# A change to a kernel

A Trainium2 kernel in Tile. Each change is traced through the code before it is run; then its result is given, and at the end why.

## The inputs

The reference program's inputs, by name, type and shape:

~~~text
x: float32 [4, 512, 512]
ctx_2048: float32 [4, 64, 512]
itok_Sx4_0_63: int32 [512, 4]
g_xattn: float32 [2]
g_ffn: float32 [2]
L0_xattn_desc_router: float32 [64, 512]
L0_xattn_W_q: float32 [512, 512]
L0_xattn_b_q: float32 [512]
L0_ffn_gate_w: float32 [32, 512]
L0_ffn_bias: float32 [32]
L0_ffn_w_gate: float32 [32, 256, 512]
L0_ffn_w_up: float32 [32, 256, 512]
L0_ffn_w_down: float32 [32, 512, 256]
L0_ffn_sg: float32 [256, 512]
L0_ffn_su: float32 [256, 512]
L0_ffn_sd: float32 [512, 256]
L1_ffn_router_w: float32 [8, 512]
L1_ffn_gate_w: float32 [8, 512, 352]
L1_ffn_up_w: float32 [8, 512, 352]
L1_ffn_down_w: float32 [8, 352, 512]
L1_ffn_s_gate_w: float32 [512, 704]
L1_ffn_s_gate_b: float32 [704]
L1_ffn_s_up_w: float32 [512, 704]
L1_ffn_s_up_b: float32 [704]
L1_ffn_s_down_w: float32 [704, 512]
L1_ffn_s_down_b: float32 [512]
~~~

## The kernel

This version passes the check below. Parts that the changes do not touch are left out, as marked.

~~~python
import math
from contextlib import ExitStack
import concourse.bass as bass
import concourse.tile as tile
from concourse import mybir
from concourse._compat import with_exitstack
from concourse.masks import make_identity
F32 = mybir.dt.float32
I32 = mybir.dt.int32
AF = mybir.ActivationFunctionType
ALU = mybir.AluOpType
AX = mybir.AxisListType
PSUM = bass.MemoryType.PSUM
DRAM = bass.MemoryType.DRAM
P = 128
B, S, D = 4, 512, 512
T = B * S
NT = T // P
TB = S // P
DC = D // P
N = 64
KSET = 4
HEADS = 16
HD = D // HEADS
# ... lines 25 to 27 left out
HC = CAP - P
NT2 = 3 * E0 // 2
NSLOT = E0 * CAP
# ... lines 31 to 33 left out
NROW = 9
NYK = 6
NW = 3
WROW = 2 * DC * I1
GROUPS = [[TB * b + g for b in range(B)] for g in range(TB)]
EARLY = 2
PLACE = {t: (g, j) for g, ts in enumerate(GROUPS) for j, t in enumerate(ts)}
EPS = 1e-5
BIG = 3.0e38
SENT = -3.3e38
HIT = 3.3e38
EXP = [1.000000032258689, 0.4999999419164143, 0.16666430800008777, 0.041668004726484326,
       0.008374195651311374, 0.0013843606757282282]
ATANH = [2.0000000079251326, 0.6666631453227477, 0.4002491838338203, 0.2796046659571802,
         0.28179035143824765]
@with_exitstack
def flamingo_gated(
# ... lines 51 to 54 left out
    gate0T, bias0, wgu0, wd0, wsgu0, wsd0,
    gate1T, wgu1, wd1, wsg1, wsu1, wsd1, sgb1, sub1, sdb1,
    out,
):
    nc = tc.nc
    V, A, G, PE = nc.vector, nc.scalar, nc.gpsimd, nc.tensor
    const = ctx.enter_context(tc.tile_pool(name="const", bufs=1))
    dram = ctx.enter_context(tc.tile_pool(name="dram", bufs=1, space=DRAM))
    sm = ctx.enter_context(tc.tile_pool(name="sm", bufs=2))
    work = ctx.enter_context(tc.tile_pool(name="work", bufs=2))
    ps_t = ctx.enter_context(tc.tile_pool(name="ps_t", bufs=2, space=PSUM))
    ps = ctx.enter_context(tc.tile_pool(name="ps", bufs=2, space=PSUM))
    h_dram = dram.tile([T, D + E0], F32, name="h_dram")
    y_dram = dram.tile([NSLOT + P, D], F32, name="y_dram")
    cnt_dram = dram.tile([(NT + 1) * E0, P], F32, name="cnt_dram")
    h4_dram = dram.tile([T, D], F32, name="h4_dram")
    slot_dram = dram.tile([E1 * T, 2], F32, name="slot_dram")
    y4_dram = dram.tile([2 * T, D], F32, name="y4_dram")
    xs = [const.tile([P, D], F32, name=f"x{t}") for t in range(NT)]
    lnT = [const.tile([P, DC, S], F32, name=f"lnT{g}") for g in range(B)]
    descT_sb = const.tile([P, DC, N], F32, name="descT_sb")
    nc.sync.dma_start(out=descT_sb, in_=descT)
    wq_sb = []
    for ec in range(DC):
        wq = work.tile([P, D], F32, name=f"wq{ec}", tag="row", bufs=NROW)
        nc.sync.dma_start(out=wq, in_=w_q[ec * P : (ec + 1) * P, :])
        wq_sb.append(wq)
    itok_sb = const.tile([P, TB, KSET], I32, name="itok_sb")
    nc.sync.dma_start(out=itok_sb, in_=itok.rearrange("(s p) k -> p s k", p=P))
    bq_sb = const.tile([P, DC], F32, name="bq_sb")
    nc.sync.dma_start(out=bq_sb, in_=b_q)
    gx = const.tile([P, 2], F32, name="gx")
    nc.sync.dma_start(out=gx, in_=g_xattn.partition_broadcast(P))
    gf = const.tile([P, 2], F32, name="gf")
    nc.sync.dma_start(out=gf, in_=g_ffn.partition_broadcast(P))
    ctx_sb = const.tile([P, B // 2, D], F32, name="ctx_sb")
    gate0_sb = const.tile([P, DC, E0], F32, name="gate0_sb")
    bias0_sb = const.tile([P, E0], F32, name="bias0_sb")
    gate1_sb = const.tile([P, DC, E1], F32, name="gate1_sb")
# ... lines 94 to 107 left out
    ident = const.tile([P, P], F32, name="ident")
    make_identity(nc, ident)
    ones = const.tile([P, P], F32, name="ones")
    V.memset(ones, 1.0)
    tri = const.tile([P, P], F32, name="tri")
# ... lines 113 to 116 left out
    inv_n = const.tile([P, P], F32, name="inv_n")
    V.memset(inv_n, 1.0 / N)
    tokid = const.tile([P, NT], I32, name="tokid")
    G.iota(tokid, pattern=[[P, NT]], base=0, channel_multiplier=1)
    tok1 = const.tile([P, NT], F32, name="tok1")
    G.tensor_scalar(tok1, tokid, 1.0, None, ALU.add)
    scope12 = ExitStack()
    sm12 = scope12.enter_context(tc.tile_pool(name="sm12", bufs=1))
    tri1 = sm12.tile([P, P], F32, name="tri1")
    G.tensor_tensor(tri1, tri, ident, ALU.add)
    ident2 = sm12.tile([P, N], F32, name="ident2")
    G.tensor_tensor(ident2, ident[:, :N], ident[:, N:], ALU.add)
    iota_i = sm12.tile([P, N], I32, name="iota_i")
    G.iota(iota_i, pattern=[[1, N]], base=0, channel_multiplier=0)
    iota_f = sm12.tile([P, N], F32, name="iota_f")
    G.tensor_copy(iota_f, iota_i)
    NQ = NT2 // 3
    slot_no = const.tile([P, NQ, 3], F32, name="slot_no")
    for r in range(3):
        G.tensor_scalar(
            slot_no[:, :, r], tok1[:, 0:1].to_broadcast([P, NQ]), -1.0 + (P if r == 1 else 0), None, ALU.add
        )
    G.tensor_scalar(slot_no[HC:, :, 1], slot_no[HC:, :, 1], -float(HC), None, ALU.add)
    odd = const.tile([P, NQ, 3], F32, name="odd")
# ... lines 141 to 143 left out
    expert_i = sm12.tile([P, NQ, 3], I32, name="expert_i")
    G.iota(expert_i, pattern=[[2, NQ], [0, 3]], base=0, channel_multiplier=0)
    expert = const.tile([P, NQ, 3], F32, name="expert")
    G.tensor_copy(expert, expert_i)
    G.tensor_tensor(expert, expert, odd, ALU.add)
    neg4e = const.tile([P, NQ, 3], F32, name="neg4e")
    G.tensor_scalar(neg4e, expert, -float(P // E0), None, ALU.mult)
    zrow_i = sm12.tile([P, NQ, 2], I32, name="zrow_i")
    G.iota(zrow_i, pattern=[[-3 * P, NQ], [-2 * P, 2]], base=NSLOT, channel_multiplier=1)
    zrow = sm12.tile([P, NQ, 2], F32, name="zrow")
    G.tensor_copy(zrow, zrow_i)
    back = sm12.tile([P, NQ, 2], F32, name="back")
    G.memset(back, 0.0)
    G.memset(back[:, :, 1], float(CAP))
    wbuf = [const.tile([P, WROW + 3 * D], F32, name=f"wbuf{w}") for w in range(NW)]
    def rsqrt_near(y, w, a):
        q = w[1]
        V.tensor_scalar(y.bitcast(I32), a.bitcast(I32), -0.5, 1597463007.0, ALU.mult, ALU.add)
        V.tensor_tensor(w[0], y, y, ALU.mult)
        V.tensor_tensor(w[0], w[0], a, ALU.mult)
        V.tensor_scalar(q, w[0], 0.375, -1.25, ALU.mult, ALU.add)
        V.tensor_tensor(q, q, w[0], ALU.mult)
        V.scalar_tensor_tensor(y, q, 1.875, y, ALU.add, ALU.mult)
    def rsqrt(a, n, tag):
        y = sm.tile([P, n], F32, name=f"rs_{tag}", tag=f"rs_{n}")
        w = sm.tile([P, 2, n], F32, name=f"rw_{tag}", tag=f"rw_{n}")
        rsqrt_near(y, (w[:, 0], w[:, 1]), a)
        w = w[:, 0]
        V.tensor_tensor(w, y, y, ALU.mult)
        V.scalar_tensor_tensor(w, w, -0.5, a, ALU.mult, ALU.mult)
        V.scalar_tensor_tensor(y, w, 1.5, y, ALU.add, ALU.mult)
        return y
    def exp_parts(e, c, m, q):
        magic = 12582912.0
        V.tensor_scalar(c, c, -87.0, None, ALU.max)
        V.tensor_scalar(m, c, 1.4426950408889634, magic, ALU.mult, ALU.add)
        V.tensor_scalar(m, m, magic, None, ALU.subtract)
        V.scalar_tensor_tensor(c, m, -0.693359375, c, ALU.mult, ALU.add)
        V.scalar_tensor_tensor(c, m, 2.12194440e-4, c, ALU.mult, ALU.add)
        V.tensor_scalar(q, c, EXP[-1], None, ALU.mult)
        for a in EXP[-2::-1]:
            V.scalar_tensor_tensor(q, q, a, c, ALU.add, ALU.mult)
        V.tensor_scalar(c.bitcast(I32), m, 127.0, 8388608.0, ALU.add, ALU.mult)
        V.scalar_tensor_tensor(e, q, 1.0, c, ALU.add, ALU.mult)
    def exp_neg(e, a, n, tag):
        m = sm.tile([P, n], F32, name=f"em_{tag}", tag=f"em_{tag}")
        q = sm.tile([P, n], F32, name=f"eq_{tag}", tag=f"eq_{tag}")
        exp_parts(e, a, m, q)
    def normalize(dst, t, mv, rstd, j):
        V.tensor_scalar(dst, xs[t], mv[:, j, 0:1], rstd[:, j : j + 1], ALU.subtract, ALU.mult)
    def transposed(dst, src, name, part=slice(0, P)):
        pt = ps_t.tile([P, DC, P], F32, name=name, tag="pt")
        for c in range(DC):
            PE.transpose(pt[:, c, :], src[:, c * P : (c + 1) * P], ident)
        A.copy(dst, pt[:, :, part])
    def top_picks(s, k, width, v8, rep, mr):
        n = s.shape[1]
        for j in range(n):
            V.max(out=v8[:, j, :], in_=s[:, j, :width])
        V.tensor_copy(rep[:, :, :k], v8[:, :, :k])
        for j in range(n):
            V.match_replace(
                out=mr[:, j, :], in_to_replace=rep[:, j, :], in_values=s[:, j, :], imm_value=HIT
            )
    before = ExitStack()
    ENG = mybir.EngineType
    before.enter_context(tc.manual_schedule(engines={ENG.PE, ENG.DVE, ENG.Activation}))
    inv_sqrt_d = 1.0 / math.sqrt(D)
    NP = 2 * TB
    def tiles2(p):
        return [GROUPS[2 * p + a][k] for k in range(B) for a in range(2)]
    zero = work.tile([P, D], F32, name="zero", tag="row", bufs=NROW)
    G.memset(zero, 0.0)
    full = sm12.tile([E0, P], F32, name="full")
# ... lines 218 to 221 left out
    chain = sm12.tile([P, 7, NP * E0], F32, name="chain")
    flat = chain.rearrange("p a n -> p (a n)")
    itok_f = sm12.tile([P, TB, KSET], F32, name="itok_f")
    V.tensor_copy(itok_f, itok_sb)
    mask, bm = chain[:, 0, :].rearrange("p (g n) -> p g n", n=N), sm12.tile([P, TB, N], F32, name="bm")
    for g in range(TB):
        V.tensor_scalar(mask[:, g, :], iota_f, itok_f[:, g, 0:1], None, ALU.is_equal)
        for k in range(1, KSET):
            V.scalar_tensor_tensor(
                mask[:, g, :], iota_f, itok_f[:, g, k : k + 1], mask[:, g, :], ALU.is_equal, ALU.max
            )
    V.tensor_scalar(bm, mask, 1.0, BIG, ALU.subtract, ALU.mult)
    pm = ps.tile([P, D], F32, name="pm", tag="g")
    for ec in range(2):
# ... lines 236 to 240 left out
    pb = ps.tile([1, N], F32, name="pb", tag="u")
# ... lines 242 to 245 left out
    msum = sm12.tile([P, 1], F32, name="msum")
    mrow = work.tile([P, D], F32, name="mrow", tag="sg")
# ... lines 248 to 250 left out
    bq_desc = sm12.tile([1, N], F32, name="bq_desc")
    V.tensor_copy(bq_desc, pb)
    pmt = ps.tile([P, DC + 1, N], F32, name="pmt", tag="u")
# ... lines 254 to 256 left out
    mT = sm12.tile([P, DC, N], F32, name="mT")
# ... lines 258 to 262 left out
    s1 = sm12.tile([P, NP, N + 6], F32, name="s1")
    G.memset(s1[:, :, N:], SENT)
    v1, rep1 = [sm12.tile([P, NP, 8], F32, name=n) for n in ("v1", "rep1")]
    G.memset(rep1, SENT)
    PARTS = [[0], [1], [2, 3]]
    stats1, scores1, wa1, gates1 = {}, {}, {}, {}
    def tiles1(u):
        return [t for g in PARTS[u] for t in GROUPS[g]]
    def look1(u):
        n = len(tiles1(u))
        s6 = sm12.tile([P, n, 6], F32, name=f"s61_{u}", tag="s61")
        mv = stats1[u] = sm12.tile([P, n, 2], F32, name=f"mv1_{u}", tag=f"mv1_{u}")
        for j, t in enumerate(tiles1(u)):
            V.bn_stats(s6[:, j, :], xs[t])
            V.bn_aggr(mv[:, j, :], s6[:, j, :])
    def score1(p):
        pss = ps.tile([P, S], F32, name=f"pss{p}", tag="g")
# ... lines 280 to 285 left out
        sT = work.tile([P, S], F32, name=f"sT{p}", tag="sg")
        A.copy(sT, pss)
        scores1[p] = ps_t.tile([P, B, 2 * N], F32, name=f"pst{p}", tag="pt")
        for k in range(B):
            PE.transpose(scores1[p][:, k, :], sT[:, k * P : (k + 1) * P], ident)
    def pick1(u):
        na = len(PARTS[u])
        n = B * na
        a = sm12.tile([P, 5, n], F32, name=f"a1_{u}", tag="a1", bufs=2)
# ... lines 295 to 309 left out
        top_picks(s, 2, N, v, rep1[:, :n], mr)
        V.tensor_tensor(d, v[:, :, 1], v[:, :, 0], ALU.subtract)
        exp_parts(r, d, m, q)
        V.tensor_scalar(d, r, 1.0, None, ALU.add)
        V.reciprocal(d, d)
        V.tensor_scalar(d, d, gx[:, 0:1], None, ALU.mult)
        wa = wa1[u] = sm12.tile([P, n, N], F32, name=f"wa{u}", tag=f"wa{n}")
# ... lines 317 to 320 left out
    norms2 = [sm12.tile([P, 5, NP], F32, name=f"n2_{p}") for p in range(2)]
    def mix1(u):
# ... lines 323 to 325 left out
        pw = ps_t.tile([P, na, 2, P], F32, name=f"pw{u}", tag="pt")
# ... lines 327 to 330 left out
        wT = work.tile([P, 2, 2, P], F32, name=f"wT{u}", tag="xnT", bufs=3)
        A.copy(wT[:, :na], pw)
        def sums(kk, a):
            for r in range(2):
                k = 2 * kk + r
                j, i = B * a + k, 2 * k + off + a
                t = tiles1(u)[j]
                po = ps.tile([P, D], F32, name=f"po1_{t}", tag="ou"[(kk * na + a) % 2])
                h = slice(r * N, (r + 1) * N)
                PE.matmul(po, lhsT=wT[h, a, kk, :], rhs=ctx_sb[h, kk, :], start=True, stop=True)
                V.scalar_tensor_tensor(
                    xs[t], po, gates1[u][:, j : j + 1], xs[t], ALU.mult, ALU.add, accum_out=a5[:, 4, i : i + 1]
                )
        def means(c):
            V.tensor_scalar(a5[:, 0, c], a5[:, 4, c], -1.0 / D, None, ALU.mult)
        def squares(i):
            t = tiles2(p)[i]
            sq = work.tile([P, S], F32, name=f"sq{t}", tag="sg")
            A.activation(sq, xs[t], AF.Square, bias=a5[:, 0, i : i + 1], accum_out=a5[:, 1, i : i + 1])
        for h in range(na):
            for kk, a in [(h, 0), (h, 1)] if na == 2 else [(0, 0), (1, 0)]:
                sums(kk, a)
            yield
            some = range(4 * h, 4 * h + 4) if na == 2 else range(off, NP, 2)
            means(slice(some[0], some[-1] + 1, some[1] - some[0]))
            for i in some:
                squares(i)
            yield
    def cols(t):
        g, j = PLACE[t]
        return lnT[g][:, :, j * P : (j + 1) * P]
    def norm2(p):
        nm, ss, va, nb, _ = [norms2[p][:, j, :] for j in range(5)]
        V.tensor_scalar(va, ss, 1.0 / D, EPS, ALU.mult, ALU.add)
        rs = rsqrt(va, NP, f"b{p}")
        V.tensor_tensor(nb, nm, rs, ALU.mult)
        norms2[p] = rs, nb
    def turn2(p):
        rs, nb = norms2[p]
        for j, t in enumerate(tiles2(p)):
            h = work.tile([P, D], F32, name=f"h{t}", tag="row", bufs=NROW)
            V.tensor_scalar(h, xs[t], rs[:, j : j + 1], nb[:, j : j + 1], ALU.mult, ALU.add)
            nc.sync.dma_start(out=h_dram[t * P : (t + 1) * P, :D], in_=h)
            transposed(cols(t), h, f"pth{t}")
    lgs = {}
    def logits2(p):
        pl = ps.tile([P, S], F32, name=f"pl{p}", tag="u")
# ... lines 378 to 383 left out
        lT = work.tile([P, S], F32, name=f"lT{p}", tag="sg")
        A.copy(lT[: 2 * E0, :], pl[: 2 * E0, :])
        plt = ps_t.tile([P, B, 2 * E0], F32, name=f"plt{p}", tag="pt")
        for k in range(B):
            PE.transpose(plt[:, k, :], lT[: 2 * E0, k * P : (k + 1) * P], ident[: 2 * E0, : 2 * E0])
        lgs[p] = sm12.tile([P, NP * E0], F32, name=f"lg{p}", tag="lg", bufs=2)
        A.copy(lgs[p], plt.rearrange("p k e -> p (k e)"))
    s2 = sm12.tile([P, NP, E0 + 2], F32, name="s2")
    G.memset(s2[:, :, E0:], SENT)
    v2, rep2 = [sm12.tile([P, NP, 8], F32, name=n) for n in ("v2", "rep2")]
    G.memset(rep2, SENT)
    sel2 = sm12.tile([P, B, TB, E0], F32, name="sel2")
    rows2 = sm12.tile([P, B, TB, E0], F32, name="rows2")
    G.memset(rows2[:, :, 0, :], 0.0)
    def gate2(p):
# ... lines 399 to 426 left out
        if p == 0:
            V.tensor_copy(rows2[:, :, 1, :], sel2[:, :, 0, :])
            V.tensor_tensor(rows2[:, :, 2, :], sel2[:, :, 0, :], sel2[:, :, 1, :], ALU.add)
        else:
            V.tensor_tensor(rows2[:, :, 3, :], rows2[:, :, 2, :], sel2[:, :, 2, :], ALU.add)
        yield
        sc4 = sc.rearrange("p (k a) e -> p k a e", a=2)
        V.tensor_tensor(sc4, sc4, sel, ALU.mult)
        r = sm12.tile([P, NP], F32, name=f"r2_{p}", tag="r2")
# ... lines 436 to 438 left out
        wts = sm12.tile([P, B, 2, E0], F32, name=f"wts{p}", tag="wts")
# ... lines 440 to 445 left out
    def load_w0(w, wgu_d, wd_d):
        wgu = wbuf[w % NW][:, : 2 * DC * I0].rearrange("p (c i) -> p c i", c=DC)
        wd = wbuf[w % NW][:, 2 * DC * I0 :][:, : I0 // P * D].rearrange("p (c d) -> p c d", d=D)
        nc.sync.dma_start(out=wgu, in_=wgu_d)
        nc.sync.dma_start(out=wd, in_=wd_d)
        return wgu, wd
    lim = const.tile([P, 2], F32, name="lim")
# ... lines 453 to 456 left out
    def shared0(g, wgu, wd, early):
        it = work.tile([P, I0 // P, S], F32, name=f"it0s_{g}", tag="it")
        for ic in range(I0 // P):
            pg = ps.tile([P, S], F32, name=f"pg0s_{g}_{ic}", tag="g")
            pu = ps.tile([P, S], F32, name=f"pu0s_{g}_{ic}", tag="u")
# ... lines 462 to 467 left out
            sg = work.tile([P, 512], F32, name=f"sg0s_{g}_{ic}", tag="sg")
            A.activation(sg, pg, AF.Silu)
            if early:
                A.mul(it[:, ic, :], pu, gf[:, 0:1])
                G.tensor_tensor(it[:, ic, :], it[:, ic, :], sg, ALU.mult)
                G.tensor_scalar(it[:, ic, :], it[:, ic, :], lim[:, 0:1], lim[:, 1:2], ALU.min, ALU.max)
            else:
                V.scalar_tensor_tensor(it[:, ic, :], sg, gf[:, 0:1], pu, ALU.mult, ALU.mult)
                V.tensor_scalar(it[:, ic, :], it[:, ic, :], lim[:, 0:1], lim[:, 1:2], ALU.min, ALU.max)
            yield
        for j, t in enumerate(GROUPS[g]):
            po = ps.tile([P, D], F32, name=f"po0s_{t}", tag="o")
# ... lines 480 to 486 left out
            if early:
                A.copy(xs[t], po)
            else:
                V.tensor_tensor(xs[t], po, xs[t], ALU.add)
            if j % 2 == 1:
                yield
    def run(steps):
        for _ in steps:
            pass
# ... lines 496 to 501 left out
    next(mix[0])
    next(mix[0])
    score1(1)
    run(pick1(1))
    look1(2)
    next(mix[1])
    next(mix[1])
    pick = pick1(2)
    next(pick)
    norm2(0)
    turn2(0)
    run(pick)
    logits2(0)
    for _ in range(2):
        next(mix[2])
        next(mix[2])
    route0, route1 = gate2(0), gate2(1)
    early0, early1 = [shared0(g, *ws0, True) for g in range(EARLY)]
    next(early0)
    next(route0)
    norm2(1)
    next(early0)
    turn2(1)
    run(route0)
    logits2(1)
    run(early0)
    next(early1)
    next(early1)
    for _ in range(4):
        next(route1)
    upto = sm12.tile([P, B + 1, E0], F32, name="upto")
    G.memset(upto[:, 0, :], 0.0)
    row_sum = sm12.tile([P, B, E0], F32, name="row_sum")
    V.tensor_tensor(row_sum, rows2[:, :, 3, :], sel2[:, :, 3, :], ALU.add)
    for k in range(B):
        V.tensor_tensor(upto[:, k + 1, :], upto[:, k, :], row_sum[:, k, :], ALU.add)
    V.tensor_tensor(rows2, rows2, upto[:, :B, None, :].to_broadcast([P, B, TB, E0]), ALU.add)
    ptot = ps.tile([P, NT, E0], F32, name="ptot", tag="g")
    prior = rows2.rearrange("p k j e -> p (k j) e")
    PE.matmul(ptot[:, : NT - 1, :], lhsT=ones, rhs=prior[:, 1:, :], start=True, stop=True)
    PE.matmul(ptot[:, NT - 1, :], lhsT=ones, rhs=upto[:, B, :], start=True, stop=True)
    run(route1)
    pcnt = ps.tile([P, B, P], F32, name="pcnt", tag="u")
    for k in range(B):
        PE.matmul(pcnt[:, k, :], lhsT=sel2[:, k, :, :], rhs=tri1, start=True, stop=False)
        PE.matmul(pcnt[:, k, :], lhsT=rows2[:, k, :, :], rhs=ones, start=False, stop=True)
    counts = work.tile([P, B, P], F32, name="counts", tag="row", bufs=NROW)
    A.copy(counts, pcnt)
    nc.sync.dma_start(out=cnt_dram[: NT * E0, :].rearrange("(k p) t -> p k t", p=P), in_=counts)
    ppos = ps.tile([P, NT, E0], F32, name="ppos", tag="o")
    PE.matmul(ppos, lhsT=tri, rhs=sel2.rearrange("p k j e -> p (k j) e"), start=True, stop=False)
    PE.matmul(ppos, lhsT=ones, rhs=prior, start=False, stop=True)
    ended = flat[:, : NT * E0]
    in_tile = sm12.tile([P, 2, E0], F32, name="in_tile")
    for h in range(2):
        V.tensor_scalar(ended, ptot.rearrange("p t e -> p (t e)"), slot_no[:, 0, h : h + 1], None, ALU.is_le)
        V.tensor_reduce(in_tile[:, h, :], ended.rearrange("p (t e) -> p e t", e=E0), AX.X, ALU.add)
    lookf = sm12.tile([P, NQ, 3], F32, name="lookf")
    for r, h, s_, p_ in ((0, 0, 0, slice(0, P)), (2, 0, 1, slice(0, P)), (1, 1, 0, slice(0, HC)), (1, 1, 1, slice(HC, P))):
        V.scalar_tensor_tensor(
            lookf[p_, :, r], in_tile[p_, h, s_::2], float(E0), expert[p_, :, r], ALU.mult, ALU.add
        )
    look2 = const.tile([P, NT2], I32, name="look2")
    V.tensor_copy(look2, lookf.rearrange("p q r -> p (q r)"))
    tok2 = const.tile([P, NT2], F32, name="tok2")
    V.scalar_tensor_tensor(
        tok2, lookf.rearrange("p q r -> p (q r)"), float(P // E0), neg4e.rearrange("p q r -> p (q r)"),
        ALU.mult, ALU.add,
    )
    slots2 = slot_no.rearrange("p q r -> p (q r)")
    get2 = const.tile([P, NT2], I32, name="get2")
    rows_of = const.tile([P, NT, 8], I32, name="rows_of")
    key2, kept2 = [
        chain[:, j : j + 2, :].rearrange("p a n -> p (a n)").rearrange("p (t e) -> p t e", e=E0) for j in (2, 4)
    ]
    back_, zrow_ = [
        v.rearrange("p q s -> p (q s)")[:, None, :].to_broadcast([P, NT, E0]) for v in (back, zrow)
    ]
    V.scalar_tensor_tensor(key2, ppos, float(P), back_, ALU.is_ge, ALU.mult)
    V.tensor_tensor(key2, key2, ppos, ALU.subtract)
    V.scalar_tensor_tensor(
        kept2, ppos, float(CAP), sel2.rearrange("p k j e -> p (k j) e"), ALU.is_lt, ALU.mult
    )
    V.tensor_tensor(key2, key2, zrow_, ALU.add)
    V.tensor_tensor(key2, key2, kept2, ALU.mult)
    run(early1)
    before.close()
    by_hand = ExitStack()
    by_hand.enter_context(tc.manual_schedule(engines={ENG.PE, ENG.DVE}))
    loop = ExitStack()
    loop.enter_context(tc.manual_schedule(engines={ENG.Pool}))
    weights, rows0, xbTs, sgs, its = {}, {}, {}, {}, {}
    def parts0(i):
        q, r = divmod(i, 3)
        if r == 1:
            return [(slice(0, HC), 2 * q), (slice(HC, P), 2 * q + 1)]
        return [(slice(0, P), 2 * q + r // 2)]
    def weights0(i):
        for _, e in parts0(i):
            if e not in weights:
                weights[e] = load_w0(1 + e, wgu0[e], wd0[e])
    FIND = [range(0, 2), range(2, 4)] + [range(i, i + 4) for i in range(4, NT2, 4)]
    found = {}
    def find0(k):
        found[k] = work.tile([P, 4, P], F32, name=f"found{k}", tag="xn")
        for j, i in enumerate(FIND[k]):
            G.indirect_dma_start(
                out=found[k][:, j, :],
                out_offset=None,
                in_=cnt_dram[:, :],
                in_offset=bass.IndirectOffsetOnAxis(ap=look2[:, i : i + 1], axis=0),
                bounds_check=(NT + 1) * E0 - 1,
                oob_is_err=False,
            )
            yield
    def count0(k):
        c, n, f = slice(FIND[k][0], FIND[k][-1] + 1), len(FIND[k]), found.pop(k)
        V.tensor_tensor(f[:, :n], f[:, :n], slots2[:, c, None].to_broadcast([P, n, P]), ALU.is_le)
        tok = tok2[:, c]
        ct = sm.tile([P, 4], F32, name=f"ct{k}", tag="ct")
        V.tensor_reduce(ct[:, :n], f[:, :n], AX.X, ALU.add)
        V.tensor_tensor(tok, tok, ct[:, :n], ALU.add)
        V.tensor_scalar(get2[:, c], tok, float(T - 1), None, ALU.min)
    def get0(i):
        rows0[i] = work.tile([P, D + E0], F32, name=f"xb{i}", tag="row", bufs=NROW)
        G.indirect_dma_start(
            out=rows0[i],
            out_offset=None,
            in_=h_dram[:, :],
            in_offset=bass.IndirectOffsetOnAxis(ap=get2[:, i : i + 1], axis=0),
            bounds_check=T - 1,
            oob_is_err=False,
        )
    def in0(i):
        xbTs[i] = work.tile([P, DC, P], F32, name=f"xbT{i}", tag="xnT", bufs=3)
        transposed(xbTs[i], rows0[i], f"ptb{i}")
    def up0(i):
        xbT, xb = xbTs.pop(i), rows0.pop(i)
        gu = ps.tile([P, 2 * I0], F32, name=f"gu{i}", tag="g")
        for c in range(DC):
            for p_, e in parts0(i):
                PE.matmul(
                    gu[p_, :], lhsT=xbT[:, c, p_], rhs=weights[e][0][:, c, :],
                    start=(c == 0), stop=(c == DC - 1),
                )
        sg = work.tile([P, 512], F32, name=f"sgb{i}", tag="sg")
        A.activation(sg[:, :I0], gu[:, :I0], AF.Silu)
        for p_, e in parts0(i):
            V.scalar_tensor_tensor(
                sg[p_, :I0], gu[p_, I0:], xb[p_, D + e : D + e + 1], sg[p_, :I0], ALU.mult, ALU.mult
            )
        sgs[i] = sg
    def turn0(i):
        pt = ps.tile([P, I0 // P, P], F32, name=f"ptj{i}", tag="u")
        sg = sgs.pop(i)
        for ic in range(I0 // P):
            PE.transpose(pt[:, ic, :], sg[:, ic * P : (ic + 1) * P], ident)
        its[i] = work.tile([P, I0 // P, P], F32, name=f"itb{i}", tag="it")
        A.copy(its[i], pt)
    def down0(i):
        it = its.pop(i)
        po = ps.tile([P, D], F32, name=f"pob{i}", tag="o")
        for ic in range(I0 // P):
            for p_, e in parts0(i):
                PE.matmul(
                    po[p_, :], lhsT=it[:, ic, p_], rhs=weights[e][1][:, ic, :],
                    start=(ic == 0), stop=(ic == I0 // P - 1),
                )
        y = work.tile([P, D], F32, name=f"y{i}", tag="row", bufs=NROW)
        V.tensor_copy(y, po)
        return y
    def mean3(b):
        pmn = ps.tile([P, D], F32, name=f"pmn{b}", tag="o")
        h = slice(b % 2 * N, (b % 2 + 1) * N)
        PE.matmul(pmn, lhsT=inv_n[h, :], rhs=ctx_sb[h, b // 2, :], start=True, stop=True)
        for t in range(b * TB, (b + 1) * TB):
            n = N if t % TB == TB - 1 else P
            V.scalar_tensor_tensor(xs[t][:n, :], pmn[:n, :], gx[:n, 1:2], xs[t][:n, :], ALU.mult, ALU.add)
    for i in range(3):
        weights0(i)
    for k in range(2):
        run(find0(k))
    count0(0)
    get0(0)
    get0(1)
    count0(1)
    get0(2)
    get0(3)
    run(find0(2))
    k2 = sm12.tile([P, NT, 8], F32, name="k2")
    for t in range(NT):
        V.max(out=k2[:, t, :], in_=key2[:, t, :])
    V.tensor_scalar(rows_of, k2, -1.0, zrow[:, 0, 0:1], ALU.mult, ALU.add)
    in0(0)
    up0(0)
    in0(1)
    turn0(0)
    for i in range(NT2):
        if i + 1 < NT2:
            up0(i + 1)
        if i + 2 < NT2:
            in0(i + 2)
        k = i // 4 + 2
        if i % 4 == 0 and k < len(FIND):
            count0(k)
            find = find0(k + 1) if k + 1 < len(FIND) else iter(())
        if i + 4 < NT2:
            get0(i + 4)
        next(find, None)
        y = down0(i)
        if i + 3 < NT2:
            weights0(i + 3)
        nc.sync.dma_start(out=y_dram[i * P : (i + 1) * P, :], in_=y)
        if i < B:
            mean3(i)
        if i + 1 < NT2:
            turn0(i + 1)
    ws0 = load_w0(1 + E0, wsgu0, wsd0)
    scope12.close()
    c4 = ctx.enter_context(tc.tile_pool(name="c4", bufs=1))
    def views4(w):
        wgu = wbuf[w % NW][:, :WROW].rearrange("p (a c i) -> p a c i", a=2, c=DC)
        return wgu, wbuf[w % NW][:, WROW:].rearrange("p (c d) -> p c d", d=D)
    chunks = [(0, P), (P, P), (2 * P, I1 - 2 * P)]
    def load_shared4(u, w):
        wgu, wd = views4(w)
        nc.sync.dma_start(out=wgu[:, 0], in_=wsg1[u])
        nc.sync.dma_start(out=wgu[:, 1], in_=wsu1[u])
        wd_d = wsd1[u]
        nc.sync.dma_start(out=wd[:, 0:2, :], in_=wd_d[0 : 2 * P, :].rearrange("(c p) d -> p c d", p=P))
        nc.sync.dma_start(out=wd[: I1 - 2 * P, 2, :], in_=wd_d[2 * P :, :])
        if u == 0:
            nc.sync.dma_start(out=wd[I1 - 2 * P : I1 - 2 * P + 1, 2, :], in_=sdb1[None, :])
    W4 = 2 + E0
    sm4 = ctx.enter_context(tc.tile_pool(name="sm4", bufs=2))
    s4 = c4.tile([P, TB, E1 + 6], F32, name="s4")
    v84 = c4.tile([P, TB, 8], F32, name="v84")
    mr4 = c4.tile([P, TB, E1 + 6], F32, name="mr4")
    rep4 = c4.tile([P, TB, 8], F32, name="rep4")
    sel4 = c4.tile([P, TB, E1], F32, name="sel4")
    G.memset(s4[:, :, E1:], SENT)
    G.memset(rep4, SENT)
    total4 = c4.tile([P, E1], F32, name="total4")
    G.memset(total4, 0.0)
    base_i = c4.tile([P, E1], I32, name="base_i")
    G.iota(base_i, pattern=[[-T, E1]], base=E1 * T, channel_multiplier=0)
    base4 = c4.tile([P, E1], F32, name="base4")
    G.tensor_copy(base4, base_i)
    ent = c4.tile([P, NT, 2, 2], F32, name="ent")
    ent_i = c4.tile([P, NT, 2], I32, name="ent_i")
    for k in range(2):
        G.iota(
            ent_i[:, :, k].rearrange("p (g j) -> p g j", g=B), pattern=[[P, B], [TB * P, TB]], base=1 + k * T,
            channel_multiplier=1,
        )
    G.tensor_copy(ent[:, :, :, 0], ent_i)
    cmask = c4.tile([P, N], F32, name="cmask")
    for h in range(2):
        G.affine_select(
            out=cmask[h * N : (h + 1) * N, :], in_=ones[h * N : (h + 1) * N, :N], compare_op=ALU.is_ge,
            fill=0.0, base=0, pattern=[[-1, N]], channel_multiplier=1,
        )
    tile_i = c4.tile([P, NT4], I32, name="tile_i")
    G.iota(tile_i, pattern=[[1, NT4]], base=0, channel_multiplier=0)
    loop.close()
    stats4 = {}
    def sums4(g, *js):
        if g not in stats4:
            stats4[g] = [sm4.tile([P, TB, n], F32, name=f"{a}4_{g}", tag=f"{a}4") for a, n in (("s6", 6), ("mv", 2))]
        s6, mv = stats4[g]
        for j in js:
            t = GROUPS[g][j]
            for k in range(K0):
                yk = c4.tile([P, D], F32, name=f"yk{t}_{k}", tag="yk", bufs=NYK)
                G.indirect_dma_start(
                    out=yk,
                    out_offset=None,
                    in_=y_dram[:, :],
                    in_offset=bass.IndirectOffsetOnAxis(ap=rows_of[:, t, k : k + 1], axis=0),
                    bounds_check=NSLOT + P - 1,
                    oob_is_err=False,
                )
                V.tensor_tensor(xs[t], xs[t], yk, ALU.add)
            if g < B - 1:
                look4(g, j)
    def look4(g, j):
        s6, mv = stats4[g]
        V.bn_stats(s6[:, j, :], xs[GROUPS[g][j]])
        V.bn_aggr(mv[:, j, :], s6[:, j, :])
    def rstd4(g, tag):
        a = sm4.tile([P, TB], F32, name=f"va4_{g}{tag}", tag="va4")
        V.tensor_scalar(a, stats4[g][1][:, :, 1], EPS, None, ALU.add)
        return rsqrt(a, TB, f"ln4_{g}{tag}")
    rows4n = {}
    def norm4(g):
        mv, rstd = stats4[g][1], rstd4(g, "d")
        for j, t in enumerate(GROUPS[g]):
            rows4n[t] = work.tile([P, D], F32, name=f"xn4_{t}", tag="row", bufs=NROW)
            normalize(rows4n[t], t, mv, rstd, j)
            A.dma_start(out=h4_dram[t * P : (t + 1) * P, :], in_=rows4n[t])
    def turn_in4(g):
        for t in GROUPS[g]:
            transposed(cols(t), rows4n.pop(t), f"pt4_{t}")
    def logits4(g):
        pl = ps.tile([P, TB, E1], F32, name=f"pl4_{g}", tag="u")
        for j, t in enumerate(GROUPS[g]):
            for c in range(DC):
                PE.matmul(
                    pl[:, j, :], lhsT=cols(t)[:, c, :], rhs=gate1_sb[:, c, :],
                    start=(c == 0), stop=(c == DC - 1),
                )
        def take():
            V.tensor_copy(s4[:, :, :E1], pl)
            for j in range(TB):
                V.max(out=v84[:, j, :], in_=s4[:, j, :E1])
            V.tensor_copy(rep4[:, :, :2], v84[:, :, :2])
            for j in range(TB):
                V.match_replace(
                    out=mr4[:, j, :], in_to_replace=rep4[:, j, :], in_values=s4[:, j, :], imm_value=HIT
                )
            V.tensor_scalar(sel4, mr4[:, :, :E1], HIT, None, ALU.is_equal)
        return take
    def places4(g):
        pc = ps.tile([P, 2, TB, E1], F32, name=f"pc4_{g}", tag="u")
        for k, w_ in enumerate((ones, tri)):
            PE.matmul(pc[:, k], lhsT=w_, rhs=sel4, start=True, stop=True)
        return pc[:, 0], pc[:, 1]
    def route4(g, ptot, pp):
        pos = sm4.tile([P, TB, E1], F32, name=f"pos4_{g}", tag="pos4")
        for j in range(TB):
            V.tensor_tensor(pos[:, j, :], total4, pp[:, j, :], ALU.add)
            V.tensor_tensor(total4, total4, ptot[:, j, :], ALU.add)
        key = sm4.tile([P, TB, E1], F32, name=f"key4_{g}", tag="key4")
        V.scalar_tensor_tensor(
            key, pos, -1.0, base4[:, None, :].to_broadcast([P, TB, E1]), ALU.mult, ALU.add
        )
        V.tensor_tensor(key, key, sel4, ALU.mult)
        k8 = sm4.tile([P, TB, 8], F32, name=f"k84_{g}", tag="k84")
        for j in range(TB):
            V.max(out=k8[:, j, :], in_=key[:, j, :])
        slot = sm4.tile([P, TB, 2], I32, name=f"slot4_{g}", tag="slot4")
        V.tensor_scalar(slot, k8[:, :, 0:2], -1.0, float(E1 * T), ALU.mult, ALU.add)
        p = sm4.tile([P, TB, E1], F32, name=f"p4_{g}", tag="p4")
        a = sm4.tile([P, TB, E1], F32, name=f"a4_{g}", tag="a4")
        V.tensor_tensor(a, s4[:, :, :E1], v84[:, :, 0:1].to_broadcast([P, TB, E1]), ALU.subtract)
        exp_neg(p.rearrange("p t e -> p (t e)"), a.rearrange("p t e -> p (t e)"), TB * E1, "d")
        V.tensor_tensor(p, p, sel4, ALU.mult)
        r = sm4.tile([P, TB], F32, name=f"r4_{g}", tag="r4")
        V.tensor_reduce(r, p, AX.X, ALU.add)
        V.reciprocal(r, r)
        V.tensor_scalar(r, r, gf[:, 1:2], None, ALU.mult)
        V.tensor_tensor(p, p, r[:, :, None].to_broadcast([P, TB, E1]), ALU.mult)
        for k in range(2):
            V.tensor_tensor(a, key, k8[:, :, k : k + 1].to_broadcast([P, TB, E1]), ALU.is_equal)
            V.tensor_tensor(a, a, p, ALU.mult)
            V.tensor_reduce(ent[:, g * TB : (g + 1) * TB, k, 1], a, AX.X, ALU.add)
        for j in range(TB):
            for k in range(2):
                i = G.indirect_dma_start(
                    out=slot_dram[:, :],
                    out_offset=bass.IndirectOffsetOnAxis(ap=slot[:, j, k : k + 1], axis=0),
                    in_=ent[:, g * TB + j, k, :],
                    in_offset=None,
                    bounds_check=E1 * T - 1,
                    oob_is_err=False,
                )
                tc.declare_no_dep(i.ins, group="slot4", reason="slots are distinct")
                tc.add_to_no_dep_group("slot4", i.ins)
    load_shared4(0, W4)
    cneg = c4.tile([P, N], F32, name="cneg")
    V.tensor_scalar(cneg, cmask, 1.0, 10000.0, ALU.subtract, ALU.mult)
    inv_sqrt_hd = 1.0 / math.sqrt(HD)
    def keys3(b):
        kb = c4.tile([P, DC, 4, N], F32, name=f"kb{b}", tag="kb", bufs=2)
        vb = c4.tile([P, HEADS // 2, 2, HD], F32, name=f"vb{b}", tag="vb", bufs=2)
        nc.sync.dma_start(out=kb, in_=kblk[b])
        nc.sync.dma_start(out=vb, in_=vblk[b])
        return kb, vb
    def stage3(pair):
        bs = (2 * pair, 2 * pair + 1)
        kbs, vbs = zip(*[keys3(b) for b in bs])
        last = GROUPS[B - 1][2 * pair : 2 * pair + 2]
        mv, rstd = stats4[B - 1][1], stats3[0]
        qs = []
        for j, t in enumerate(last):
            q = work.tile([P, D], F32, name=f"q{t}", tag="xn")
            normalize(q, t, mv, rstd, 2 * pair + j)
            qs.append(q)
        yield
        qT2 = work.tile([P, 2, DC, N], F32, name=f"qT{pair}", tag="xnT", bufs=3)
        qTs = [qT2[:, j] for j in range(2)]
        for qT, q, t in zip(qTs, qs, last):
            transposed(qT, q, f"ptq{t}", part=slice(P - N, P))
        yield
        at = lnT[B - 1][:, 0:2, :].rearrange("p c (h k) -> p (c h) k", k=N)
        aT = lnT[B - 1][:, 2:4, :].rearrange("p c (r m) -> p (c r) m", m=P)
        pqs = []
        for half in range(2):
            pq = ps.tile([P, 8, N], F32, name=f"pq{pair}_{half}", tag="g")
            for j, b in enumerate(bs):
                for cc in range(2):
                    c = 2 * half + cc
                    PE.matmul(
                        pq[j * N : (j + 1) * N, 4 * cc : 4 * cc + 4, :],
                        lhsT=qTs[j][:, c, :], rhs=kbs[j][:, c, :, :], start=True, stop=True,
                    )
            pqs.append(pq)
        yield
        for half, pq in enumerate(pqs):
            V.scalar_tensor_tensor(
                at[:, 8 * half : 8 * half + 8, :], pq, inv_sqrt_hd,
                cmask[:, None, :].to_broadcast([P, 8, N]), ALU.mult, ALU.mult,
            )
        V.tensor_tensor(at, at, cneg[:, None, :].to_broadcast([P, HEADS, N]), ALU.add)
        mx = sm.tile([P, HEADS], F32, name=f"mx{pair}", tag="mx")
        V.tensor_reduce(mx, at, AX.X, ALU.max)
        V.tensor_tensor(at, at, mx[:, :, None].to_broadcast([P, HEADS, N]), ALU.subtract)
        A.activation(at, at, AF.Exp)
        yield
        V.tensor_reduce(mx, at, AX.X, ALU.add)
        V.reciprocal(mx, mx)
        V.tensor_tensor(at, at, mx[:, :, None].to_broadcast([P, HEADS, N]), ALU.mult)
        yield
        for half in range(2):
            pt = ps_t.tile([P, 4, P], F32, name=f"pta{pair}_{half}", tag="pt")
            for r in range(4):
                h0 = 8 * half + 2 * r
                PE.transpose(pt[:, r, :], at[:, h0 : h0 + 2, :].rearrange("p h k -> p (h k)"), ident)
            A.copy(aT[:, 4 * half : 4 * half + 4, :], pt)
        pas = []
        for j, b in enumerate(bs):
            pa = ps.tile([P, D], F32, name=f"pa{b}", tag="o")
            for r in range(HEADS // 2):
                PE.matmul(
                    pa[N:P, r * 2 * HD : (r + 1) * 2 * HD],
                    lhsT=aT[:, r, j * N : (j + 1) * N], rhs=vbs[j][:, r, :, :], start=True, stop=True,
                )
            pas.append(pa)
        yield
        for t, pa in zip(last, pas):
            V.scalar_tensor_tensor(xs[t][N:, :], pa[N:, :], gx[N:, 1:2], xs[t][N:, :], ALU.mult, ALU.add)
        yield
    gb_sb = c4.tile([P, 2, 3], F32, name="gb_sb")
    ub_sb = c4.tile([P, 2, 3], F32, name="ub_sb")
    nc.sync.dma_start(out=gb_sb, in_=sgb1)
    nc.sync.dma_start(out=ub_sb, in_=sub1)
    def shared4(u, w, g):
        wgu, wd = views4(w)
        it = work.tile([P, 3, S], F32, name=f"it1_{u}_{g}", tag="it")
        extra = 1 if u == 0 else 0
        if extra:
            G.memset(it[I1 - 2 * P : I1 - 2 * P + 1, 2, :], 1.0)
        for ic, (i0, ni) in enumerate(chunks):
            pg = ps.tile([P, S], F32, name=f"pg1_{u}_{g}_{ic}", tag="g")
            pu = ps.tile([P, S], F32, name=f"pu1_{u}_{g}_{ic}", tag="u")
            for a, p_ in enumerate((pg, pu)):
                for c in range(DC):
                    PE.matmul(
                        p_[:ni, :], lhsT=wgu[:, a, c, i0 : i0 + ni], rhs=lnT[g][:, c, :],
                        start=(c == 0), stop=(c == DC - 1),
                    )
            yield
            sg = work.tile([P, S], F32, name=f"sg1_{u}_{g}_{ic}", tag="sg")
            A.activation(sg[:ni, :], pg[:ni, :], AF.Silu, bias=gb_sb[:ni, u, ic : ic + 1])
            V.scalar_tensor_tensor(
                it[:ni, ic, :], pu[:ni, :], ub_sb[:ni, u, ic : ic + 1], sg[:ni, :], ALU.add, ALU.mult
            )
            yield
        for j, t in enumerate(GROUPS[g]):
            po = ps.tile([P, D], F32, name=f"po1_{u}_{t}", tag="o")
            for ic, (_, ni) in enumerate(chunks):
                k = ni + (extra if ic == 2 else 0)
                PE.matmul(
                    po, lhsT=it[:k, ic, j * P : (j + 1) * P], rhs=wd[:k, ic, :],
                    start=(ic == 0), stop=(ic == 2),
                )
            V.scalar_tensor_tensor(xs[t], po, gf[:, 1:2], xs[t], ALU.mult, ALU.add)
            if u == 1:
                nc.sync.dma_start(out=out[t * P : (t + 1) * P, :], in_=xs[t])
            yield
    stats3 = []
    d0, d1, d2, d3 = dense = [shared4(0, W4, g) for g in range(B)]
    att0, att1 = [stage3(pair) for pair in range(2)]
    def step(gen, n=1):
        for _ in range(n):
            next(gen)
    late2, late3 = [shared0(g, *ws0, False) for g in (2, 3)]
    run(late2)
    sums4(0, 0, 1)
    step(late3)
    sums4(0, 2)
    step(late3)
    step(late3)
    sums4(0, 3)
    step(late3)
    norm4(0)
    turn_in4(0)
    step(d0, 2)
    sums4(1, 0)
    step(d0, 2)
    sums4(1, 1)
    step(d0, 2)
    sums4(1, 2)
    step(d0, 2)
    sums4(1, 3)
    step(d0, 2)
    norm4(1)
    take = logits4(0)
    turn_in4(1)
    take()
    step(d1, 2)
    sums4(3, 0)
    counts = places4(0)
    step(d1, 2)
    sums4(3, 1)
    route4(0, *counts)
    step(d1, 2)
    sums4(3, 2)
    step(d1, 2)
    sums4(3, 3)
    step(d1, 2)
    for j in range(TB):
        look4(3, j)
    stats3.append(rstd4(3, "c"))
    take = logits4(1)
    step(att0)
    step(att1)
    step(att0)
    take()
    step(att1)
    step(att0)
    step(att1)
    counts = places4(1)
    step(att0, 2)
# ... lines 1036 to 1064 left out
    plan = c4.tile([P, 2, E1], F32, name="plan")
    magic = 12582912.0
    ntl, first = plan[:, 0, :], plan[:, 1, :]
    V.tensor_scalar(ntl, total4, 1.0 / P, 0.5 - 1.0 / (2 * P), ALU.mult, ALU.add)
    V.tensor_scalar(ntl, ntl, magic, magic, ALU.add, ALU.subtract)
    V.memset(first, 0.0)
    for e in range(1, E1):
        V.tensor_tensor(first[:, e : e + 1], first[:, e - 1 : e], ntl[:, e - 1 : e], ALU.add)
    eid = c4.tile([P, NT4], F32, name="eid")
    same = c4.tile([P, NT4], F32, name="same")
    tile_f = c4.tile([P, NT4], F32, name="tile_f")
    tile_c = c4.tile([P, NT4], F32, name="tile_c")
    V.tensor_copy(tile_f, tile_i)
    V.tensor_copy(tile_c, tile_i)
    part_f = c4.tile([P, 1], F32, name="part_f")
# ... lines 1080 to 1087 left out
    column, more = tile_f, c4.tile([P, NT4], F32, name="more")
# ... lines 1089 to 1091 left out
    pick4 = c4.tile([P, NT4], F32, name="pick4")
    V.tensor_scalar(pick4, column, part_f, None, ALU.is_equal)
    step(d2, 5)
    tab4 = c4.tile([P, P, 2], F32, name="tab4")
    nc.sync.dma_start(out=tab4, in_=slot_dram.rearrange("(c p) k -> c p k", p=P))
    pslot = ps.tile([P, 2, NT4], F32, name="pslot", tag="u")
    for k in range(2):
        PE.matmul(pslot[:, k, :], lhsT=tab4[:, :, k], rhs=pick4, start=True, stop=True)
    slots = c4.tile([P, 2, NT4], F32, name="slots")
    V.tensor_copy(slots, pslot)
    gat4 = c4.tile([P, NT4], I32, name="gat4")
    put4 = c4.tile([P, NT4], I32, name="put4")
    gatf, putf = column, pick4
    V.tensor_scalar(gatf, slots[:, 0, :], 1.0, 1.0, ALU.max, ALU.subtract)
    V.tensor_scalar(putf, gatf, float(T), -float(T), ALU.is_ge, ALU.mult)
    V.tensor_tensor(gat4, gatf, putf, ALU.add)
    V.tensor_scalar(putf, slots[:, 0, :], 0.0, float(4 * T), ALU.is_equal, ALU.mult)
    V.scalar_tensor_tensor(put4, slots[:, 0, :], -1.0, putf, ALU.add, ALU.add)
    wrow = c4.tile([P, NT4], I32, name="wrow")
    V.scalar_tensor_tensor(wrow, same, float(4 * E1 * P), eid, ALU.mult, ALU.add)
    run(d2)
    def gather(out_, src, idx, n):
        G.indirect_dma_start(
            out=out_,
            out_offset=None,
            in_=src[:, :],
            in_offset=bass.IndirectOffsetOnAxis(ap=idx, axis=0),
            bounds_check=n - 1,
            oob_is_err=False,
        )
    xrs, xrTs, sgs, its = {}, {}, {}, {}
    def weights4(i):
        wgu, wd = views4(W4 + 1 + i)
        gather(wgu.rearrange("p a c i -> p (a c i)"), wgu1, wrow[:, i : i + 1], E1 * P)
        gather(wd.rearrange("p c d -> p (c d)"), wd1, wrow[:, i : i + 1], E1 * P)
    def rows4(i):
        xrs[i] = work.tile([P, D], F32, name=f"xr{i}", tag="row", bufs=NROW)
        gather(xrs[i], h4_dram, gat4[:, i : i + 1], T)
    def in4(i):
        xrTs[i] = work.tile([P, DC, P], F32, name=f"xrT{i}", tag="xnT", bufs=3)
        transposed(xrTs[i], xrs.pop(i), f"ptr{i}")
    def up4(i):
        (wgu, _), xbT = views4(W4 + 1 + i), xrTs.pop(i)
        pg = ps.tile([P, I1], F32, name=f"pgr{i}", tag="g")
        pu = ps.tile([P, I1], F32, name=f"pur{i}", tag="u")
        for a, p_ in enumerate((pg, pu)):
            for c in range(DC):
                PE.matmul(p_, lhsT=xbT[:, c, :], rhs=wgu[:, a, c, :], start=(c == 0), stop=(c == DC - 1))
        sg = work.tile([P, 512], F32, name=f"sgr{i}", tag="sg")
        A.activation(sg[:, :I1], pg, AF.Silu)
        V.scalar_tensor_tensor(sg[:, :I1], pu, slots[:, 1, i : i + 1], sg[:, :I1], ALU.mult, ALU.mult)
        sgs[i] = sg
    def turn4(i):
        pt = ps_t.tile([P, 3, P], F32, name=f"pti{i}", tag="pt")
        it = work.tile([P, 3, P], F32, name=f"itr{i}", tag="it")
        sg = sgs.pop(i)
        for ic, (i0, ni) in enumerate(chunks):
            PE.transpose(pt[:ni, ic, :], sg[:, i0 : i0 + ni], ident)
        A.copy(it[:, 0:2, :], pt[:, 0:2, :])
        A.copy(it[: I1 - 2 * P, 2, :], pt[: I1 - 2 * P, 2, :])
        its[i] = it
    def down4(i):
        (_, wd), it = views4(W4 + 1 + i), its.pop(i)
        po = ps.tile([P, D], F32, name=f"por{i}", tag="o")
        for ic, (i0, ni) in enumerate(chunks):
            PE.matmul(po, lhsT=it[:ni, ic, :], rhs=wd[:ni, ic, :], start=(ic == 0), stop=(ic == 2))
        yr = work.tile([P, D], F32, name=f"yr{i}", tag="row", bufs=NROW)
# ... lines 1159 to 1178 left out
    for i in range(NT4):
# ... lines 1180 to 1188 left out
        if i + 1 < NT4:
            turn4(i + 1)
    by_hand.close()
    load_shared4(1, W4 + 1 + NT4)
    for t in [t for ts in GROUPS for t in ts]:
        for k in range(2):
            yr = work.tile([P, D], F32, name=f"y4_{t}_{k}", tag="row", bufs=NROW)
# ... lines 1196 to 1200 left out
def _host_layout(i):
    import numpy as np
    def k_major(w):
        w = np.asarray(w)
        *lead, k, m = w.shape
        w = w.reshape(*lead, k // P, P, m)
        return np.ascontiguousarray(np.moveaxis(w, -3, -2))
    def t(w):
        return np.swapaxes(np.asarray(w), -1, -2)
    def halves(w):
        w = np.asarray(w)
        return np.moveaxis(w.reshape(w.shape[0], 2, I1), 1, 0)
    def beside(g, u):
        return np.concatenate([t(g), t(u)], axis=-1)
    def by_chunk(v):
        v = np.pad(np.asarray(v).reshape(2, I1), ((0, 0), (0, 3 * P - I1)))
        return np.ascontiguousarray(v.reshape(2, 3, P).transpose(2, 0, 1))
    c = np.ascontiguousarray
    ctxs = np.asarray(i["ctx_2048"])
    kblk = np.zeros((B, 4, HD, DC, 4, N), ctxs.dtype)
    vblk = np.zeros((B, 2, N, HEADS // 2, 2, HD), ctxs.dtype)
    for j in range(4):
        kblk[:, j, :, :, j] = ctxs.reshape(B, N, DC, 4, HD)[:, :, :, j].transpose(0, 3, 2, 1)
    for j in range(2):
        vblk[:, j, :, :, j] = ctxs.reshape(B, N, HEADS // 2, 2, HD)[:, :, :, j]
    kblk = kblk.reshape(B, P, DC, 4, N)
    vblk = vblk.reshape(B, P, HEADS // 2, 2, HD)
    return {
        "x": c(np.asarray(i["x"]).reshape(T, D)),
# ... lines 1230 to 1254 left out
        "wsd1": c(np.asarray(i["L1_ffn_s_down_w"]).reshape(2, I1, D)),
        "sgb1": by_chunk(i["L1_ffn_s_gate_b"]),
        "sub1": by_chunk(i["L1_ffn_s_up_b"]),
        "sdb1": c(np.asarray(i["L1_ffn_s_down_b"])),
    }
def kernel(**inputs):
# ... lines 1261 to 1264 left out
    for name, a in _host_layout(inputs).items():
        arrays[f"in_{name}_dram"] = a
        args.append(
            nc.dram_tensor(f"in_{name}_dram", a.shape, mybir.dt.from_np(a.dtype), kind="ExternalInput").ap()
        )
    args.append(nc.dram_tensor("out_0_dram", (T, D), F32, kind="ExternalOutput").ap())
# ... lines 1271 to 1275 left out
~~~

## The check

Each version is built for the chip and then run in the instruction-level simulator with its race detector on. The run must end, and the outputs must be finite and agree with the reference within bounds. A version can fail by a data race, a semaphore race, a deadlock, NaN or inf, wrong values, a read of memory that it has not written, or a refusal by the build. The simulator fills memory that was never written with NaN and refuses most reads of bytes that still belong to an earlier tile. Tile gives a tile its slot at its first write; tiles of one tag take their slots in the order in which the code first writes them, while other ready work may be reordered; a deadlock over slots is found when the kernel is built.

## Change 1, to the kernel above

~~~diff
--- before.py
+++ after.py
@@ -587,7 +587,7 @@
     run(early1)
     before.close()
     by_hand = ExitStack()
-    by_hand.enter_context(tc.manual_schedule(engines={ENG.PE, ENG.DVE}))
+    by_hand.enter_context(tc.manual_schedule(engines={ENG.PE, ENG.DVE, ENG.SP}))
     loop = ExitStack()
     loop.enter_context(tc.manual_schedule(engines={ENG.Pool}))
     weights, rows0, xbTs, sgs, its = {}, {}, {}, {}, {}
~~~

### Trace

1. The diff has one hunk. `by_hand` now keeps SP in written order beside PE and DVE. It touches no tile, bank, tag, shape or index. It affects every `nc.sync.dma_start` between this line and `by_hand.close()`: `load_w0`, the `y_dram` stores, `load_shared4(0, W4)`, `gb_sb`/`ub_sb`, `keys3`, `tab4`, and whatever the omitted lines issue on SP.

2. When can written order on SP block? A wait on an instruction written earlier cannot close a cycle. The danger is an SP DMA that makes the first write of a tile whose slot is freed only by a reader written later. Before the change such a DMA could be placed later, with other SP DMAs passing it. Now everything behind it on SP waits too.

3. Layer-0 weight loads. `wbuf` tiles are const with one slot each, so only access dependencies count. Before the loop, e0 goes to wbuf[1] and e1 to wbuf[2]. At i=0, `weights0(3)` loads e2 with w=3 into wbuf[0], last read by `run(early1)`, written earlier. At i=1, `weights0(4)` loads e3 with w=4 into wbuf[1], last read by `down0(1)`, called just above it. A middle trip, i=4, loads e5 (w=6, wbuf[0]) for `parts0(7)`; its last reader is e2's `down0(4)`, again just above. On the last trips `if i + 3 < NT2` stops the loads. `ws0 = load_w0(1 + E0, ...)` follows the whole loop. All of these waits point backward.

4. Do the `y_dram` stores hold up tag "row"? Per trip the first writes are xb(i+4), then y(i). With NROW = 9, counting nine back in steady state, xb(i+4) follows y(i-5), whose store is already written; y(i) follows xb(i), last read by `up0(i)`, one trip earlier. In the first trips `zero`, `h` and `counts` are the predecessors, all with earlier users. No forward wait here.

5. `load_shared4(0, W4)`, `gb_sb` and `ub_sb` write const or single-use c4 tiles whose predecessors have finished in written order. `norm4` stores through `A.dma_start`, outside SP.

6. `keys3` makes first writes on SP: `kb` tag "kb" bufs=2, `vb` tag "vb" bufs=2. Each call issues kb, then vb. The list comprehension in `stage3` calls it for both b of a pair, so pair 0 issues kb0, vb0, kb1, vb1 and fills both slots of both tags. Pair 1 issues kb2, vb2, kb3, vb3 and needs slots back.

7. Yields of `stage3`: step 1 keys and q; 2 qT; 3 `pq` matmuls reading `kbs`; 4 exp; 5 normalization; 6 `pa` matmuls reading `vbs`; 7 the add. Printed driver order: att0 #1, att1 #1, att0 #2, `take()`, att1 #2, att0 #3, att1 #3, `places4(1)`, att0 #4 and #5. Att0 #6 can only come after that, in the omitted lines or later; its exact place is not needed.

8. Can kb2 be issued? It needs a kb slot of pair 0, freed by the `pq` matmuls of att0 #3. Those need qT0 and kb0/kb1, with no later SP DMA. PE reaches them: att1 #2 needs only q tiles and `ps_t`. So kb2 is delayed but possible.

9. Can vb2 be issued next? vb0 and vb1 hold both slots, and their only readers are the `rhs=vbs[j][:, r, :, :]` matmuls of att0 #6. vb2 therefore waits for att0 #6.

10. What does PE need to reach att0 #6? PE is also in written order, and att1 #3 is written before it. In att1 #3, half 0, j=1 reads `kbs[1]`, which is kb3. The kb3 DMA is on SP behind vb2.

11. The cycle: vb2 waits for the vb0 release (att0 #6 on PE); att0 #6 follows att1 #3 on PE; att1 #3 waits for kb3; kb3 follows vb2 on SP. Might another slot free vb2 early? The tag has two slots and pair 0's two tiles are both unread until #6, so none does. Before the change SP was not in the set, so kb3 could go ahead of vb2 and break the cycle.

12. Remaining places, briefly. The `tab4` load is behind the block as well. No new operand, space or semaphore use arises. SP stores in the omitted final loop come later and cannot undo the cycle.

13. Weighing: one fault, certain on every schedule since SP and PE are both fixed and the slot counts are printed. It is a slot deadlock, expected to be found when the kernel is built, ahead of any simulation. The forecast is D.

Verdict before the run: it deadlocks (chance of passing: 4 in 100).

### Result

The version deadlocked.

~~~text
DeadlockException: Deadlock detected!
Tile vb2_3853 (needed by I-3855, InstDMACopy from kernel.py::878) is waiting for a slot of tag 'vb' of pool 'c4' (bufs=2); all of that tag's slots are held by vb0_3841, vb1_3845.
Tile yk10_0_4074 (needed by I-4077, InstDMACopy from kernel.py::776) is waiting for a slot of tag 'yk' of pool 'c4' (bufs=6); all of that tag's slots are held by yk6_0_4010, yk6_1_4015, yk6_2_4020, yk6_3_4025, yk6_4_4030, yk6_5_4035.
If the tiles on a line above must be live at the same time, raise bufs= for their tag or give some of them another tag.
  line 1271, in kernel: with tile.TileContext(nc) as tc:
~~~

## Trying a fix

Step 11 of the trace found this cycle, with steps 9 and 10 as its deciding parts: the message's `vb2_3853`, held off by `vb0_3841` and `vb1_3845` at `bufs=2`, is that wait. The second line, `yk10_0_4074` behind six held `yk6` tiles, is likely its consequence through the stalled DVE order. A repair must put kb3 ahead of vb2.

~~~diff
--- before.py
+++ after.py
@@ -872,13 +872,18 @@
     V.tensor_scalar(cneg, cmask, 1.0, 10000.0, ALU.subtract, ALU.mult)
     inv_sqrt_hd = 1.0 / math.sqrt(HD)
-    def keys3(b):
-        kb = c4.tile([P, DC, 4, N], F32, name=f"kb{b}", tag="kb", bufs=2)
-        vb = c4.tile([P, HEADS // 2, 2, HD], F32, name=f"vb{b}", tag="vb", bufs=2)
-        nc.sync.dma_start(out=kb, in_=kblk[b])
-        nc.sync.dma_start(out=vb, in_=vblk[b])
-        return kb, vb
+    def keys3(bs):
+        kbs, vbs = [], []
+        for b in bs:
+            kb = c4.tile([P, DC, 4, N], F32, name=f"kb{b}", tag="kb", bufs=2)
+            nc.sync.dma_start(out=kb, in_=kblk[b])
+            kbs.append(kb)
+        for b in bs:
+            vb = c4.tile([P, HEADS // 2, 2, HD], F32, name=f"vb{b}", tag="vb", bufs=2)
+            nc.sync.dma_start(out=vb, in_=vblk[b])
+            vbs.append(vb)
+        return kbs, vbs
     def stage3(pair):
         bs = (2 * pair, 2 * pair + 1)
-        kbs, vbs = zip(*[keys3(b) for b in bs])
+        kbs, vbs = keys3(bs)
         last = GROUPS[B - 1][2 * pair : 2 * pair + 2]
         mv, rstd = stats4[B - 1][1], stats3[0]
~~~

SP now issues kb2 and kb3 before vb2. Both need only the `pq` matmuls of att0 #3, so att1 #3 can run, PE can reach att0 #6, and that frees both vb slots. No slot, byte or bank is added. The remaining risk is a left-out SP transfer, behind vb2, that PE or DVE needs before att0 #6, or a second slot cycle in the left-out final loop. Neither appears in printed lines, so a pass is the likelier result. Chance of passing: 85 in 100.

The patched version passed the check.

The pass confirms that loading kb3 ahead of vb2 breaks the cycle; the patched version was not run on a chip. It cures the fault for the check and keeps SP in the set, giving up only the order kb, vb within a pair. "A repair must put kb3 ahead of vb2" is false: a third `vb` slot would break this cycle too. The account of `yk10_0_4074` is a guess at left-out lines.

## Why change 1 failed

The deciding rule is that a load waiting for a slot in a fixed order holds up every later load of its queue, so none of those may feed work that must run before the reader that frees the slot. It comes from the code's written order and the message's slot holders. Before the change SP was in no manual set here, so kb3 could pass vb2.

On a chip. The build stops while the instructions are being ordered, so no program exists and nothing reaches a chip.

The trace in hindsight. Steps 6 to 11 decided it, and they hold: the slot counts, the driver order and the four links of the cycle. The message confirms the vb wait and its two holders; kb3 and the PE half come from the code, and the patched version's pass bears them out.

Step 4 is false in part: "In the first trips `zero`, `h` and `counts` are the predecessors". Sixteen `h` tiles and `counts` are first written between `zero` and xb0, so nine back from xb0, xb4 and y0 is an `h`; `counts` precedes xb6, and `zero` precedes none of the loop's tiles. The conclusion there is unaffected.

Step 7 left the exact place of att0 #6 to omitted lines, soundly, because the printed calls end at att0 #5. The trace did not foresee the yk wait, whose `sums4` call for tile 6 is not printed.

To carry over. When a DMA queue is put in written order beside PE, list its first writes of tiles in few-slot tags, and check that no load behind a slot wait feeds, directly or through other work, an instruction that must run before the reader that frees the slot, as every PE instruction written before a PE reader must. Interleaved generators, as with `kb` and `vb` here, need this across both pairs.
